# Pipelined expert encoder: gather, gated convolutions, two-map attention, feed-forward

A Trainium2 kernel in raw Bass, and a series of changes to it. Each change is traced through the code, then its result is given.

For each of `NB` blocks the kernel gathers token embeddings, runs six gated convolution layers, normalises, forms queries, keys and values, runs attention for 16 units (two maps of 8 heads), gates the two maps, and finishes with an expert feed-forward part. One loop trip covers 128 steps: the attention of one block is interleaved with the `POST` tasks that finish a block and the `PRE` tasks that prepare the next one, at steps chosen in Python by `plan`. The tensor, scalar, vector and pool engines each run their share of the tasks, while the sync engine issues the loads into the four-slot rings `qst` and `kst`. Each of the first four engines has a `side_sem` that counts its finished tasks; `upto` turns a task name into the count another engine waits for, and finer semaphores such as `s_pv`, `s_st` and `s_max` order the attention steps. At start-up `s_init` and `s_load` order the memsets, the 44 parameter loads and the first use of the buffers.

## The inputs

The reference program's inputs, by name, type and shape:

~~~text
x: int32 [16, 1024]
L0_tok_emb_table: float32 [3750, 128]
L0_tok_W_e2h: float32 [128, 128]
L0_tok_b_e2h: float32 [128]
L0_tok_conv_w: float32 [6, 256, 128, 3]
L0_tok_conv_b: float32 [6, 256]
L0_tok_W_h2e: float32 [128, 128]
L0_tok_b_h2e: float32 [128]
L0_attn_Wq1: float32 [128, 128]
L0_attn_Wk1: float32 [128, 128]
L0_attn_Wq2: float32 [128, 128]
L0_attn_Wk2: float32 [128, 128]
L0_attn_Wv: float32 [128, 128]
L0_attn_Wo: float32 [128, 128]
L0_attn_gw1: float32 [8, 32]
L0_attn_gb1: float32 [32]
L0_attn_gw2: float32 [32, 16]
L0_attn_gb2: float32 [16]
L0_attn_gw3: float32 [16, 1]
L0_attn_gb3: float32 [1]
L0_ffn_ln_g: float32 [128]
L0_ffn_ln_b: float32 [128]
L0_ffn_attn_w: float32 [128, 128]
L0_ffn_attn_b: float32 [128]
L0_ffn_gate_w: float32 [8, 128]
L0_ffn_fc1_w: float32 [8, 512, 128]
L0_ffn_fc1_b: float32 [8, 512]
L0_ffn_fc2_w: float32 [8, 128, 512]
L0_ffn_fc2_b: float32 [8, 128]
L0_ffn_next_w: float32 [128, 128]
L0_ffn_next_b: float32 [128]
~~~

## The kernel

This version passes the check below. Parts that the changes do not touch are left out, as marked.

~~~python
from contextlib import ExitStack
import numpy as np
import concourse.bass as bass
from concourse import mybir
F32 = mybir.dt.float32
BF16 = mybir.dt.bfloat16
I32 = mybir.dt.int32
ALU = mybir.AluOpType
ACT = mybir.ActivationFunctionType
AX = mybir.AxisListType.X
P = 128
L = 1024
T = L // P
H = 8
HD = P // H
VW = HD + 1
U = 2 * H
STEPS = U * T
E = 8
FC = 4
WS = 4
NW = P // WS
LAYERS, TAPS = 6, 3
RING = 4
NPART = 6
KSC = NPART * HD
KST = KSC + 3
Q_PART = (0, 0, 0, 1, 1, 2)
K_PART = (0, 1, 2, 0, 1, 0)
LAG_T = T + 4
LAG_V = LAG_T + 2
CH = 256
NC = L // CH
RES = 0.7071067811865476
EPS = 1e-5
QC = L // 4
def two(kind):
    return [(kind, 0), (kind, 1)]
CONV = [("conv" + half, l, c) for l in range(LAYERS) for c in range(NC) for half in "ag"]
QK = [[("qk", a, w, k) for w in range(2) for k in range(2)] for a in range(2)]
PRE = [("gather",)] + two("embT") + two("e2h") + CONV + two("h2e") + [("ln1",)] + two("xnT") + QK[0] + two("v")
POST = ([("snap",), ("std",), ("win",), ("hid1",), ("hid2",), ("logit",), ("alpha",)] + two("attT") + two("wo")
# ... lines 43 to 45 left out
ENGINES = {
    "msplit": ("pool",), "mrow": ("dve",), "unit": ("dve", "pool"), "vcopy": ("pool",), "hcopy": ("pool",), "snap": ("pool", "act"),
    "std": ("act",),
    "win": ("pe", "dve"), "hid1": ("pe", "dve"), "hid2": ("pe", "dve"), "logit": ("pe", "act", "pool"),
    "alpha": ("pe", "dve", "pool"), "attT": ("pe", "act"), "wo": ("pe", "dve"), "ln2": ("dve", "pool"),
    "ln3": ("dve", "pool"), "nT": ("pe", "act"), "attw": ("pe", "act"), "fc1": ("pe", "act"), "gelu1": ("act",),
    "fc2": ("pe", "act"), "next": ("pe", "dve"), "gelu2": ("act", "pool"), "gather": (), "embT": ("pe", "act"),
    "e2h": ("pe", "act"), "conva": ("pe", "act"), "convg": ("pe", "act", "pool"), "h2e": ("pe", "dve"),
    "ln1": ("dve", "pool"), "xnT": ("pe", "act"), "qk": ("pe", "act", "pool"), "v": ("pe", "dve"),
}
READER = {k: ("dve" if "dve" in v else "act") for k, v in ENGINES.items() if "pe" in v}
COST = {"win": 5, "hid1": 9, "hid2": 9, "logit": 8, "alpha": 3, "attT": 4, "wo": 9, "nT": 4,
        "attw": 7, "fc1": 9, "fc2": 18, "next": 9, "embT": 4, "e2h": 9, "conva": 13, "convg": 13, "h2e": 9, "xnT": 4,
        "qk": 9, "v": 9}
GAP = {("std",): 2, ("win",): 2, ("hid1",): 2, ("hid2",): 2, ("logit",): 2, ("alpha",): 2, ("attT", 0): 3,
       ("wo", 0): 2, ("ln3",): 5, ("nT", 0): 6, ("attw", 0): 2, ("gelu1",): 1, ("fc2", 0): 4, ("next", 0): 2,
       ("embT", 0): 1, ("e2h", 0): 2, ("conva", 0, 0): 2, ("h2e", 1): 3, ("ln1",): 2, ("xnT", 0): 5,
       **{task: 2 for task in QK[0]}}
SLOTS = {"ln1": (2, 3, 4), "ln2": (0, 1, 2, 3, 4), "ln3": (0, 1, 2, 3), "alpha": (0, 1, 2, 3, 4),
         "gelu2": (0, 1, 2, 3, 4), "snap": (0, 1), "hcopy": (0, 1, 2, 3, 4)}
def plan():
    at = {n: [] for n in range(STEPS)}
    for j in range(U):
        at[j * T].append(("mrow", j))
        at[j * T + LAG_V % T - 1].append(("unit", j))
    for n, task in {1: QK[1][0], 3: QK[1][1], 4: ("vcopy", 0), 5: QK[1][2], 9: QK[1][3], 10: ("gather",),
                    14: ("vcopy", 1)}.items():
        at[n].append(task)
    post, pre = [list(POST), T + LAG_V % T + 2], [list(PRE[1:]), T + 6]
    cost = lambda tasks: sum(COST.get(t[0], 0) for t in tasks)
    share = cost(BODY_TASKS) / (STEPS - 2 * T)
    for n in range(STEPS):
        for stage in (post, pre):
            tasks, first = stage
            while tasks and first <= n and n % T in SLOTS.get(tasks[0][0], range(T)):
                task = tasks[0]
                done = cost([t for m in range(n) for t in at[m]])
                on_pe = task[0] in COST
                if on_pe and (cost(at[n]) or stage is pre and done + COST[task[0]] / 2 > share * (n + 1)):
                    break
                at[n].append(tasks.pop(0))
                if task == ("wo", 1):
                    at[n].append(("hcopy",))
                first = n + (GAP.get(tasks[0], 1) if tasks else 0)
            stage[1] = first
    assert not post[0] and not pre[0], (post, pre)
# ... lines 92 to 94 left out
BODY_TASKS = [("mrow", j) for j in range(U)] + [("unit", j) for j in range(U)] + QK[1] + POST + PRE
STEP = plan()
BODY = [task for n in range(STEPS) for task in STEP[n]]
TAIL = [("mrow", 0), ("unit", 0), ("unit", 1)] + POST
PHASES = {"pre": PRE, "body": BODY, "tail": TAIL}
class Side:
    def __init__(self, sems):
        self.sems = sems
    def upto(self, phase, i, eng, task):
        tasks = PHASES[phase]
        n = 0 if task is None else tasks.index(task) + 1
        count = sum(eng in ENGINES[t[0]] for t in tasks[:n])
        if phase == "pre":
            return count
        count += sum(eng in ENGINES[t[0]] for t in PRE)
        return i * sum(eng in ENGINES[t[0]] for t in BODY) + count
def tower_kernel(nc, ids, table, consts, w_e2h, b_e2h, conv_w, conv_b, w_h2e, b_h2e, wq1, wk1, wq2, wk2, wv, wo,
                 gw1, gb1, gw2, gb2, gw3, gb3, ln_g, ln_b, attn_w, attn_b, fc1_w, fc1_b, fc2_w, fc2_b,
                 next_w, next_b, out):
    NB = ids.shape[0] - 1
    with ExitStack() as ctx:
        def sb(name, shape, dt=F32):
            return ctx.enter_context(nc.sbuf_tensor(name, shape, dt))
        def sem(name):
            return ctx.enter_context(nc.semaphore(name))
        ps_s = ctx.enter_context(nc.psum_tensor("ps_s", [P, 2, L], F32))
        ps_t = ctx.enter_context(nc.psum_tensor("ps_t", [P, 2, 512], F32))
        ps_o = ctx.enter_context(nc.psum_tensor("ps_o", [P, 512], F32))
        ps_w = ctx.enter_context(nc.psum_tensor("ps_w", [P, 512], F32))
        cst = sb("cst", [P, P + NW + P])
        ident = cst[:, 0:P]
        win_mean = cst[:, P:P + NW]
        win_rep = cst[0:NW, P + NW:P + NW + P]
        cw = sb("cw", [P, LAYERS, TAPS, 2 * P])
        cb = sb("cb", [P, 2 * LAYERS])
        cb_half = sb("cb_half", [P, 2 * LAYERS])
        we2h, wh2e = sb("we2h", [P, P]), sb("wh2e", [P, P])
        wqk = sb("wqk", [P, 2, 2, P])
        wv_s, wo_s, wattn, wnext = sb("wv_s", [P, P]), sb("wo_s", [P, P]), sb("wattn", [P, P]), sb("wnext", [P, P])
        col = sb("col", [P, 2])
        row = sb("row", [P, 4, P])
        g1 = sb("g1", [H * 8, 2, P])
        g2 = sb("g2", [P, 4 * HD])
        g3 = sb("g3", [4 * HD, 4])
        g1b, g2b = sb("g1b", [P, 1]), sb("g2b", [4 * HD, 1])
        g3b, g3h = sb("g3b", [NW, 1]), sb("g3h", [NW, 1])
        rs_pow = sb("rs_pow", [P, T])
        part = sb("part", [P, 2, 2, 3, L], BF16)
        qst = sb("qst", [KST, RING, L], BF16)
        kst = sb("kst", [KST, RING, L], BF16)
# ... lines 145 to 204 left out
        def wait_side(eng, phase, i, of, task=None):
            eng.wait_ge(side_sem[of], side.upto(phase, i, of, task))
        def wait_bank(eng, phase, i, task):
            tasks = PHASES[phase]
            before = [t for t in tasks[:tasks.index(task)] if t[0] in READER]
            if before:
                wait_side(eng, phase, i, READER[before[-1][0]], before[-1])
            elif phase == "body":
                wait_side(eng, phase, i, "act")
                wait_side(eng, phase, i, "dve")
            elif phase == "tail":
                wait_side(eng, phase, i, "act")
                wait_side(eng, phase, i, "dve")
        def wait_own(eng, phase, i, name, task):
            tasks = PHASES[phase]
            before = [t for t in tasks[:tasks.index(task)] if name in ENGINES[t[0]]]
            if before or phase != "pre":
                wait_side(eng, phase, i, name, before[-1] if before else None)
        def setup_loads(eng):
            n = 0
            pairs = [(cst[:, :], consts), (cw[:, :, :, :], conv_w), (cb[:, :], conv_b), (we2h[:, :], w_e2h),
                     (wh2e[:, :], w_h2e), (wqk[:, 0, 0, :], wq1), (wqk[:, 0, 1, :], wk1), (wqk[:, 1, 0, :], wq2),
                     (wqk[:, 1, 1, :], wk2), (wv_s[:, :], wv), (wo_s[:, :], wo), (wattn[:, :], attn_w),
                     (wnext[:, :], next_w), (col[:, 0:1], b_e2h), (col[:, 1:2], attn_b)]
            for k, b in enumerate((b_h2e, next_b, ln_g, ln_b)):
                pairs.append((row[:, k, :], b.to_broadcast([P, P])))
            for h in range(H):
                pairs.append((g1[8 * h:8 * h + 8, h // 4, 32 * (h % 4):32 * (h % 4) + 32], gw1))
            for j in range(4):
                pairs.append((g2[32 * j:32 * j + 32, HD * j:HD * j + HD], gw2))
                pairs.append((g3[HD * j:HD * j + HD, j:j + 1], gw3))
                pairs.append((g1b[32 * j:32 * j + 32, :], gb1))
                pairs.append((g2b[HD * j:HD * j + HD, :], gb2))
            pairs.append((g3b[:, :], gb3.to_broadcast([NW, 1])))
            for dst, src in pairs:
                eng.dma_start(dst, src).then_inc(s_load, 16)
                n += 1
            return n
        N_LOADS = 15 + 4 + H + 16 + 1
        block = ctx.enter_context(nc.Block())
        @block.sync
        def _(sp):
            def settle():
                sp.nop(nofuse=True)
            sp.wait_ge(s_init, 1)
            assert setup_loads(sp) == N_LOADS
            def load_ids(b):
                sp.dma_start(idx[:, :], ids[b]).then_inc(s_idx, 16)
            def load_unit(u):
                a, h, r = u // H, u % H, u % RING
                for g in range(NPART):
                    for dst, w, c in ((qst, 0, Q_PART[g]), (kst, 1, K_PART[g])):
                        sp.dma_start(dst[HD * g:HD * g + HD, r, :], part[HD * h:HD * h + HD, a, w, c, :])\
                          .then_inc(s_ring[r], 16)
            def store_mrow(phase, i, j):
                wait_side(sp, phase, i, "dve", ("mrow", j))
                settle()
                for b in range(4):
                    sp.dma_start(qst[KSC:KST, (j - 1) % RING, :].rearrange("c (t b q) -> c t b q", t=T, b=4)[:, :, b, :],
                                 mrow[32 * b:32 * b + 3 * T, :]).then_inc(s_mrow, 16)
            def load_expert(phase, i, e):
                wait_side(sp, phase, i, "pe")
                settle()
                wait_side(sp, phase, i, "act")
                settle()
                for dst, src in ((fc1s[:, :], fc1_w[e]), (fc2s[:, :, :], fc2_w[e]), (fc1bs[:, :], fc1_b[e]),
                                 (fc2bs[:, :], fc2_b[e])):
                    sp.dma_start(dst, src).then_inc(s_exw, 16)
            def store_out(phase, i):
                wait_side(sp, phase, i, "pool", ("gelu2",))
                settle()
                sp.dma_start(out[i], z[:, :, :]).then_inc(s_out, 16)
            load_ids(0)
            wait_side(sp, "pre", 0, "pool", QK[0][-1])
            load_unit(0)
            with sp.Fori(0, NB // E) as group, sp.Fori(0, E) as e:
                i = group * E + e
                sp.wait_ge(s_emb, i * (16 * T) + 16 * T)
                settle()
                load_ids(i + 1)
                load_expert("body", i, e)
                for j in range(U):
                    if j:
                        sp.wait_ge(s_st, i * (2 * STEPS) + 2 * (T * (j - 3) + T - 1 + LAG_T) + 2)
                    else:
                        sp.wait_ge(s_exp, i * (2 * STEPS) + 2)
                    settle()
                    if j + 1 in (U // 2, U):
                        wait_side(sp, "body", i, "pool", QK[(j + 1) % U // H][-1])
                        settle()
                    store_mrow("body", i, j)
                    load_unit((j + 1) % U)
                    if ("gelu2",) in sum((STEP[n] for n in range(j * T, j * T + T)), []):
                        store_out("body", i)
            load_expert("tail", NB, 0)
            store_mrow("tail", NB, 0)
            store_out("tail", NB)
            sp.wait_ge(s_out, 16 * (NB + 2))
        @block.tensor
        def _(pe):
            def mm(dst, lhs, rhs, start=True, stop=True, **kw):
                return nc.tensor.matmul(dst, lhs, rhs, start=start, stop=stop, **kw)
            def scores(i, n):
                u, t = n // T, n % T
                if t == 0:
                    pe.wait_ge(s_ring[u % RING], i * (4 * 12 * 16) + 12 * 16 * (u // RING + 1))
                pe.wait_ge(s_min, i * STEPS + n + 1)
                for c in range(2):
                    last = mm(ps_s[:, n % 2, 512 * c:512 * c + 512], qst[0:KSC, u % RING, P * t:P * t + P],
                              kst[0:KSC, u % RING, 512 * c:512 * c + 512])
                last.then_inc(s_scores, 1)
            def scores_t(i, n):
                m = (n - LAG_T) % STEPS
                u, t = m // T, m % T
                if t == 0:
                    pe.wait_ge(s_mrow, i * (U * 64) + 64 * (n // T + 2))
                for c in range(2):
                    pe.wait_ge(s_exp, i * (2 * STEPS) + 2 * n + c + 1)
                    mm(ps_t[:, c, :], kst[:, u % RING, P * t:P * t + P], qst[:, u % RING, 512 * c:512 * c + 512])\
                        .then_inc(s_st, 1)
            def weighted(i, n, count=True):
                m = (n - LAG_V) % STEPS
                h, t = m // T % H, m % T
                if count:
# ... lines 329 to 331 left out
                    if m == 0:
                        wait_side(pe, "body", i, "pool", ("vcopy", 0))
                    if m == 6 * T:
                        wait_side(pe, "body", i, "pool", ("vcopy", 1))
                blocks = exps[:, (n - 2) % RING, :].rearrange("p (t q c) -> p q t c", t=T, q=4)
                for q in range(4):
                    last = mm(ps_o[32 * q:32 * q + 32, 0:QC], v_cur[:, t, VW * h:VW * h + 32],
                              blocks[:, q], start=(t == 0), stop=(t == T - 1))
                if count:
                    last.then_inc(s_pv, 1)
            def turn(src, k):
                for q in range(4):
                    last = nc.tensor.transpose(ps_w[:, P * q:P * q + P], src[:, 4 * k + q, :], ident)
                return last
            def task(phase, i, tk):
# ... lines 347 to 411 left out
                elif kind == "embT":
                    pe.wait_ge(s_emb, (16 * T) if phase == "pre" else (i + 2) * (16 * T))
                    last = turn(emb, tk[1])
                elif kind == "e2h":
# ... lines 416 to 445 left out
                last.then_inc(side_sem["pe"], 1)
            pe.wait_ge(s_load, 16 * N_LOADS)
            pe.wait_ge(s_init, 3)
            for n in range(-((-LAG_V) % T), 0):
                weighted(0, n, count=False)
# ... lines 451 to 472 left out
        def _(act):
            def squares(i, n):
                r, t = n // T % RING, n % T
                if t == 0:
                    wait_side(act, "body", i, "pool", ("unit", n // T - 2) if n // T > 1 else None)
                act.wait_ge(s_max, i * STEPS + n + 1)
                act.wait_ge(s_sq, i * STEPS + n + 1)
                nc.scalar.activation(junk[:, n % 2, :], ps_s[:, n % 2, :], ACT.Exp, bias=negmax[:, r, t:t + 1],
                                     accum_out=sumsq[:, r, t:t + 1]).then_inc(s_sq, 1)
            def exp_t(i, n):
                act.wait_ge(s_pv, i * STEPS + n + 1)
                for c in range(2):
                    act.wait_ge(s_st, i * (2 * STEPS) + 2 * n + c + 1)
                    nc.scalar.activation(exps[:, n % RING, 512 * c:512 * c + 512], ps_t[:, c, :], ACT.Exp,
                                         scale=0.5).then_inc(s_exp, 1)
            def ident_act(dst, src, **kw):
                return nc.scalar.activation(dst, src, ACT.Identity, **kw)
            def copy(dst, src):
                return nc.scalar.activation(dst, src, ACT.Copy)
            def task(phase, i, tk):
# ... lines 493 to 496 left out
                if "pe" in ENGINES[kind]:
                    w("pe", tk)
                if kind == "snap":
                    w("pool", ("unit", 1))
                    last = nc.scalar.activation(gtmp[:, 0, :], dif_all[:, :, :].rearrange("p u t -> p (u t)"),
                                                ACT.Exp, scale=0.5)
                elif kind == "std":
                    w("pool", ("snap",))
                    for a in range(2):
                        last = nc.scalar.activation(
                            gin[:, :, :, 4 * a + 1].rearrange("p t h -> p h t"),
                            gtmp[:, 3, U * T // 2 * a:U * T // 2 * (a + 1)].rearrange("p (h t) -> p h t", h=H),
                            ACT.Sqrt)
                elif kind == "logit":
                    last = nc.scalar.activation(alpha_w[:, 0, :], ps_w[0:NW, 0:T * H], ACT.Tanh, bias=g3h[:, :],
                                                scale=0.5)
                elif kind in ("attT", "nT"):
                    last = copy(chan[:, 512 * tk[1]:512 * tk[1] + 512], ps_w[:, :])
                elif kind == "attw":
                    last = ident_act(xa[:, CH * tk[1]:CH * tk[1] + CH], ps_w[:, 0:CH], bias=col[:, 1:2])
                elif kind == "fc1":
                    _, c, j = tk
                    if (c, j) == (0, 0):
                        act.wait_ge(s_exw, i * 64 + 64)
                    for q in range(2):
                        f = 2 * j + q
                        last = ident_act(hpre[:, f, CH * c:CH * c + CH], ps_w[:, CH * q:CH * q + CH],
                                         bias=fc1bs[:, f:f + 1])
                elif kind == "gelu1":
                    w("act", ("fc1", NC - 1, 1))
                    for f in range(FC):
                        last = nc.scalar.activation(hpre[:, f, :], hpre[:, f, :], ACT.Gelu)
                elif kind == "fc2":
                    last = ident_act(y[:, CH * tk[1]:CH * tk[1] + CH], ps_w[:, 0:CH], bias=fc2bs[:, :])
                elif kind == "gelu2":
                    w("dve", ("next", 1))
# ... lines 533 to 559 left out
                last.then_inc(side_sem["act"], 1)
            act.wait_ge(s_load, 16 * N_LOADS)
            act.wait_ge(s_init, 3)
            nc.scalar.activation(g3h[:, :], g3b[:, :], ACT.Copy, scale=0.5)
            nc.scalar.activation(cb_half[:, :], cb[:, :], ACT.Copy, scale=0.5).then_inc(s_init, 1)
            act.wait_ge(s_init, 4)
            act.sem_inc(s_sq, 2)
            act.sem_inc(s_exp, 2)
# ... lines 568 to 586 left out
        def _(dve):
            pos = {"n": 0, "base": 0}
            def chain(i, ins):
                pos["n"] += 1
                ins.then_inc(s_dchain, 1)
                dve.wait_ge(s_dchain, i * pos["per"] + pos["base"] + pos["n"] if pos["loop"] else pos["base"] + pos["n"])
            def row_max(i, n):
                r, t = n // T % RING, n % T
                if t == 0:
                    wait_side(dve, "body", i, "pool", ("unit", n // T - 2) if n // T > 1 else None)
                dve.wait_ge(s_scores, i * STEPS + n + 1)
                nc.vector.tensor_reduce(negmax[:, r, t:t + 1], ps_s[:, n % 2, :], axis=AX, op=ALU.max, negate=True)\
                    .then_inc(s_max, 1)
            def row_min(i, n):
                r, t = n // T % RING, n % T
                dve.wait_ge(s_sq, i * STEPS + n + 3)
                nc.vector.tensor_reduce(rowmin[:, r, t:t + 1], ps_s[:, n % 2, :], axis=AX, op=ALU.min)\
                    .then_inc(s_min, 1)
            def divide(phase, i, j):
                u = (j - 2) % U
                if j == 2:
                    wait_side(dve, phase, i, "pool", ("snap",))
                dve.wait_ge(s_pv, i * STEPS + T * j + LAG_V % T + 2)
                nc.vector.transpose(o_t[:, :], ps_o[:, 0:QC]).then_inc(s_ot, 1)
                dve.wait_ge(s_ot, i * U + j + 1)
                o = o_t[:, :].rearrange("p (t c) -> p t c", t=T)
                chain(i, nc.vector.reciprocal(recip[:, u, :], o[:, :, HD]))
                nc.vector.tensor_tensor(mean_all[:, u, :], o[:, :, HD], recip[:, u, :], ALU.mult)
                return nc.vector.tensor_tensor(o_all[:, u, :, :], o[:, :, 0:HD],
                                               recip[:, u, :].unsqueeze(2).to_broadcast([P, T, HD]), ALU.mult)
            def moments(i, src, k):
                for t in range(T):
                    last = nc.vector.bn_stats(bn[:, t, :], src[:, t, :])
                chain(i, last)
                dve.nop(nofuse=True)
                for t in range(T):
                    last = nc.vector.bn_aggr(mv[:, k, t, :], bn[:, t, :])
                return last
            def task(phase, i, tk):
                kind = tk[0]
                if "dve" not in ENGINES[kind]:
                    return
                w = lambda of, t: wait_side(dve, phase, i, of, t)
                if "pe" in ENGINES[kind]:
                    w("pe", tk)
                four = ps_w[:, :].rearrange("p (q c) -> p q c", q=4)
                if kind == "mrow":
                    j = tk[1]
                    w("pool", ("msplit", j) if j else None)
                    dve.wait_ge(s_mrow, i * (U * 64) + 64 * (j + 1))
                    last = nc.vector.transpose(mrow[:, :], mparts[:, :, :].rearrange("p c t -> p (c t)"))
                elif kind == "unit":
                    wait_own(dve, phase, i, "dve", tk)
                    last = divide(phase, i, tk[1])
                elif kind == "win":
                    last = nc.vector.tensor_copy(winm[:, :], ps_w[0:H * 8, 0:T * NW])
                elif kind == "hid1":
                    last = nc.vector.tensor_scalar(hid1[:, :, :].rearrange("p g w -> p (g w)"), ps_w[:, :],
                                                   g1b[:, :], 0.0, ALU.add, ALU.max)
                elif kind == "hid2":
                    last = nc.vector.tensor_scalar(hid2[:, :, :].rearrange("p g w -> p (g w)"), ps_w[0:4 * HD, :],
                                                   g2b[:, :], 0.0, ALU.add, ALU.max)
                elif kind == "alpha":
                    last = nc.vector.tensor_copy(alpha_q[:, :], ps_w[:, 0:T * H])
                elif kind == "wo":
# ... lines 652 to 685 left out
            for t in (g1, g2, g3):
                last = nc.vector.memset(t[:].rearrange("p a b -> p (a b)") if len(t.shape) == 3 else t[:, :], 0.0)
            last.then_inc(s_init, 1)
            for t in (negmax, rowmin, sumsq):
                nc.vector.memset(t[:, :, :], 0.0)
# ... lines 691 to 700 left out
            last = nc.vector.memset(kst[KSC:KST, :, :], 1.0)
            last.then_inc(s_init, 1)
            dve.sem_inc(s_min, 2)
            dve.sem_inc(s_out, 16)
            dve.wait_ge(s_load, 16 * N_LOADS)
            dve.wait_ge(s_init, 4)
            for tk in PRE:
                task("pre", 0, tk)
# ... lines 709 to 725 left out
        def _(pool):
            pos = {"n": 0, "base": 0, "loop": False, "per": 0}
            def chain(i, ins):
                pos["n"] += 1
                ins.then_inc(s_pchain, 1)
                pool.wait_ge(s_pchain, i * pos["per"] + pos["base"] + pos["n"] if pos["loop"]
                             else pos["base"] + pos["n"])
            tt = nc.gpsimd.tensor_tensor
            def ts(*args):
                pool.nop(nofuse=True)
                return nc.gpsimd.tensor_scalar(*args)
            def copy(dst, src):
                return ts(dst, src, 1.0, 1.0, ALU.mult, ALU.mult)
            def statistics(phase, i, j):
                u = (j - 2) % U
                r = u % RING
                wait_side(pool, phase, i, "dve", ("unit", j))
                pool.wait_ge(s_sq, i * STEPS + max(T * (j - 2) + T + 2, 2))
                if j == 2:
                    wait_side(pool, phase, i, "act", ("snap",))
                tt(dif_all[:, u, :], rowmin[:, r, :], negmax[:, r, :], ALU.add)
                chain(i, tt(sq_all[:, u, :], sumsq[:, r, :], recip[:, u, :], ALU.mult))
                return tt(sq_all[:, u, :], sq_all[:, u, :], recip[:, u, :], ALU.mult)
            def normalise(i, dst, src, k):
                chain(i, ts(rstd[:, k, :], mv[:, k, :, 1], 1.0, EPS, ALU.mult, ALU.add))
                chain(i, tt(rstd[:, k, :], rstd[:, k, :], rs_pow[:, :], ALU.pow))
                chain(i, tt(dst[:, :, :], src[:, :, :], mv[:, k, :, 0].unsqueeze(2).to_broadcast([P, T, P]),
                            ALU.subtract))
                return tt(dst[:, :, :], dst[:, :, :], rstd[:, k, :].unsqueeze(2).to_broadcast([P, T, P]), ALU.mult)
            def task(phase, i, tk):
                kind = tk[0]
                w = lambda of, t: wait_side(pool, phase, i, of, t)
                if kind == "gather":
                    b = 0 if phase == "pre" else i + 1
                    pool.wait_ge(s_idx, 16 if phase == "pre" else i * 16 + 32)
                    w("pe", None)
                    pool.nop(nofuse=True)
                    for t in range(T):
                        nc.gpsimd.indirect_dma_start(out=emb[:, t, :], out_offset=None, in_=table[:, :],
                                                     in_offset=bass.IndirectOffsetOnAxis(ap=idx[:, t:t + 1], axis=0))\
                            .then_inc(s_emb, 16)
                    return
                if "pool" not in ENGINES[kind]:
                    return
                wait_own(pool, phase, i, "pool", tk)
                if kind == "unit":
# ... lines 772 to 781 left out
                elif kind == "vcopy":
# ... lines 783 to 786 left out
                    else:
                        pool.wait_ge(s_pv, i * STEPS + LAG_V - 1 + 3)
                        last = copy(v_cur[:, :, 6 * VW:H * VW], v_next[:, :, 6 * VW:])
                elif kind == "hcopy":
                    w("dve", ("wo", 1))
                    last = copy(h_cur[:, :, :], h_next[:, :, :])
                elif kind == "snap":
# ... lines 794 to 800 left out
                    def feature(f, fn):
                        for a in range(2):
                            last = fn(gin[:, :, :, 4 * a + f].rearrange("p t h -> p h t"), a)
                        return last
                    def of(src, a):
                        return src[:, H * a:H * a + H, :]
                    def of2(k, a):
                        return gtmp[:, k, U * T // 2 * a:U * T // 2 * (a + 1)].rearrange("p (h t) -> p h t", h=H)
# ... lines 809 to 815 left out
                    last = feature(3, lambda dst, a: tt(dst, of2(0, a), of(recip, a), ALU.mult))
                elif kind == "logit":
                    w("act", tk)
                    last = ts(alpha_w[:, 1, :], alpha_w[:, 0, :], 0.5, 0.5, ALU.mult, ALU.add)
                elif kind == "alpha":
                    w("dve", tk)
                    flat = lambda t: t[:, :, :].rearrange("p t (h d) -> p (t h) d", h=H)
                    chain(i, tt(flat(att), flat(odif), alpha_q[:, :].unsqueeze(2).to_broadcast([P, T * H, HD]),
                                ALU.mult))
                    last = tt(flat(att), flat(att), flat(o2), ALU.add)
                elif kind == "ln2":
                    w("dve", tk)
                    last = normalise(i, x2, h2, 0)
                elif kind == "ln3":
                    w("dve", tk)
                    w("pe", ("attT", 1))
                    chain(i, normalise(i, att, x2, 1))
                    chain(i, tt(att[:, :, :], att[:, :, :], row[:, 2, :].unsqueeze(1).to_broadcast([P, T, P]),
                                ALU.mult))
                    last = tt(att[:, :, :], att[:, :, :], row[:, 3, :].unsqueeze(1).to_broadcast([P, T, P]), ALU.add)
                elif kind == "gelu2":
                    w("act", tk)
                    last = tt(z[:, :, :], z[:, :, :], h2[:, :, :], ALU.add)
                elif kind == "convg":
                    _, l, c = tk
                    w("act", tk)
                    x_in = xc[:, l % 2, 1 + CH * c:1 + CH * c + CH]
                    x_out = xc[:, (l + 1) % 2, 1 + CH * c:1 + CH * c + CH]
                    ts(ctmp[:, 3, :], x_in, RES, 1.0, ALU.mult, ALU.mult)
                    chain(i, tt(ctmp[:, 0, :], ug[:, c % 2, :], va[:, c % 2, :], ALU.mult))
                    chain(i, tt(ctmp[:, 1, :], ctmp[:, 0, :], va[:, c % 2, :], ALU.add))
                    chain(i, ts(ctmp[:, 2, :], ctmp[:, 1, :], 0.5, RES, ALU.mult, ALU.mult))
                    last = tt(x_out, ctmp[:, 2, :], ctmp[:, 3, :], ALU.add)
                elif kind == "ln1":
                    w("dve", tk)
                    last = normalise(i, xn, h_next, 2)
                elif kind == "qk":
                    _, a, which, k = tk
                    w("act", tk)
                    dst = part[:, a, which, :, 512 * k:512 * k + 512]
                    chain(i, copy(dst[:, 0, :], stage[:, k, :]))
                    chain(i, tt(srest, stage[:, k, :], dst[:, 0, :], ALU.subtract))
                    chain(i, copy(dst[:, 1, :], srest))
                    last = tt(dst[:, 2, :], srest, dst[:, 1, :], ALU.subtract)
                last.then_inc(side_sem["pool"], 1)
            for t in (v_next, v_cur, h_cur):
                nc.gpsimd.memset(t[:, :, :], 0.0)
            nc.gpsimd.memset(mparts[:, :, :], 0.0)
            last = nc.gpsimd.memset(o_all[:, :, :, :], 0.0)
            chain(0, last)
            pool.wait_ge(s_load, 16 * N_LOADS)
            for t in (v_next, v_cur):
                last = nc.gpsimd.memset(t[:, :, 0:H * VW].rearrange("p t (h c) -> p t h c", c=VW)[:, :, :, HD:VW],
                                        1.0)
            last.then_inc(s_init, 1)
            pool.sem_inc(s_pv, 2)
            pool.wait_ge(s_init, 4)
            for tk in PRE:
                task("pre", 0, tk)
            per = 0
            for tk in BODY:
                per += {"msplit": 3, "unit": 1, "snap": 4, "alpha": 1, "ln2": 3, "ln3": 5, "convg": 3, "ln1": 3, "qk": 3}.get(tk[0], 0)
            pos.update(loop=True, base=pos["n"], n=0, per=per)
            with pool.Fori(0, NB // E) as group, pool.Fori(0, E) as e:
                i = group * E + e
                for n in range(STEPS):
                    for tk in STEP[n]:
                        task("body", i, tk)
            assert pos["n"] == pos["per"], pos
            pos.update(n=0)
            for tk in TAIL:
                task("tail", NB, tk)
def _constants():
    c = np.zeros((P, P + NW + P), np.float32)
    c[:, 0:P] = np.eye(P)
    for q in range(P):
        c[q, P + q // WS] = 1.0 / WS
        c[q // WS, P + NW + q] = 1.0
    return c
def kernel(**inputs):
# ... lines 896 to 899 left out
    ids = np.zeros((nb + 1, P, T), np.int32)
    ids[:nb] = a["x"].reshape(nb, T, P).transpose(0, 2, 1)
    f = {k[3:]: v for k, v in a.items() if k.startswith("L0_")}
    before = [(e - 1) % E for e in range(E)]
    arrays = {
        "ids": ids, "table": f["tok_emb_table"], "consts": _constants(),
        "w_e2h": f["tok_W_e2h"], "b_e2h": f["tok_b_e2h"].reshape(P, 1),
        "conv_w": f["tok_conv_w"].transpose(2, 0, 3, 1),
        "conv_b": f["tok_conv_b"].reshape(2 * LAYERS, P).T,
        "w_h2e": f["tok_W_h2e"], "b_h2e": f["tok_b_h2e"].reshape(1, P),
        "wq1": f["attn_Wq1"], "wk1": f["attn_Wk1"], "wq2": f["attn_Wq2"], "wk2": f["attn_Wk2"],
        "wv": f["attn_Wv"], "wo": f["attn_Wo"],
        "gw1": f["attn_gw1"], "gb1": f["attn_gb1"].reshape(-1, 1), "gw2": f["attn_gw2"],
        "gb2": f["attn_gb2"].reshape(-1, 1), "gw3": f["attn_gw3"], "gb3": f["attn_gb3"].reshape(1, 1),
        "ln_g": f["ffn_ln_g"].reshape(1, P), "ln_b": f["ffn_ln_b"].reshape(1, P),
        "attn_w": f["ffn_attn_w"].T, "attn_b": f["ffn_attn_b"].reshape(P, 1),
        "fc1_w": f["ffn_fc1_w"].transpose(0, 2, 1)[before],
        "fc1_b": f["ffn_fc1_b"].reshape(E, FC, P).transpose(0, 2, 1)[before],
        "fc2_w": f["ffn_fc2_w"].reshape(E, P, FC, P).transpose(0, 3, 2, 1)[before],
        "fc2_b": f["ffn_fc2_b"].reshape(E, P, 1)[before],
        "next_w": f["ffn_next_w"].T, "next_b": f["ffn_next_b"].reshape(1, P),
    }
    nc = _bacc.Bacc("TRN2", target_bir_lowering=False, num_devices=1)
    feed, args = {}, {}
    for name, v in arrays.items():
        v = np.ascontiguousarray(v)
        feed[f"in_{name}"] = v
        args[name] = nc.dram_tensor(f"in_{name}", v.shape, mybir.dt.from_np(v.dtype), kind="ExternalInput").ap()
    store = nc.dram_tensor("out_dram", (nb + 1, T, P, P), F32, kind="ExternalOutput").ap()
# ... lines 929 to 932 left out
~~~

## The check

Each version is built for the chip and then run in the instruction-level simulator with its race detector on. The run must end, and the outputs must be finite and agree with the reference within bounds. A version can fail by a data race (a PSUM bank conflict among them), a semaphore race, a deadlock, NaN or inf, wrong values, a read of memory that it has not written, or a refusal by the build. The simulator fills memory that was never written with NaN and refuses most reads of bytes that still belong to an earlier tile.

## Change 1, to the kernel above

~~~diff
--- before.py
+++ after.py
@@ -867,7 +867,8 @@
             for t in (v_next, v_cur):
                 last = nc.gpsimd.memset(t[:, :, 0:H * VW].rearrange("p t (h c) -> p t h c", c=VW)[:, :, :, HD:VW],
                                         1.0)
-            last.then_inc(s_init, 1)
+            pool.wait_ge(s_load, 16 * N_LOADS)
+            pool.sem_inc(s_init, 1)
             pool.sem_inc(s_pv, 2)
             pool.wait_ge(s_init, 4)
             for tk in PRE:
~~~

The change replaces the `s_init` increment attached to the last `v_next`/`v_cur` memset with a second wait on `s_load` and a separate `pool.sem_inc(s_init, 1)`. Two things are to be checked: whether the ones columns of `v_cur` are written before the raised `s_init` lets `weighted` read them, and whether `s_load` can reach `16 * N_LOADS` without needing this `s_init` increment.

`last` is the ones memset of `v_cur`, the second pass of `for t in (v_next, v_cur)`. The `chain` above it waits for the `o_all` memset, which is issued earlier, so it says nothing about the ones memsets. `pool.sem_inc(s_init, 1)` is attached to no engine instruction. The Trainium skill's page "PSUM — Partial Sum Buffer" states that a sequencer instruction waits only until earlier instructions are dispatched, not until they complete.

`s_init` reaches 3 from the vector engine's two increments and this one, since the scalar engine waits for 3 before it adds its own. The tensor engine waits for 3 and then runs `weighted(0, n, count=False)`. For n = -2, m is 112, which is head 6: it reads 32 columns of `v_cur` from `6 * VW`, the ones column `6 * VW + 16` among them.

`s_load` needs 44 × 16 = 704 from loads that the sync engine issues after the vector engine's first increment. The pool engine already waited for 704 before these memsets, so the repeated wait passes and orders nothing. The matmul can read `v_cur` while its memset is still writing.

Verdict: it fails with a data race.

Result: the version failed with a data race.

~~~text
RaceCondition: Single-core race (core 0)
READ(v_cur) without proper synchronization with prior op WRITE(v_cur) which is Pool instruction #11, but this READ is only synchronized with Pool instructions through #9.
Prior Instruction I-8436 :  PL Memset out=[dt.float32@v_cur_set+16:[[1208, 128], [151, 8], [17, 8]]] mode=Const constant=1065353216 
Current Instruction I-599 :  PE Matmult wait:S[s_init]>=3 out=[dt.float32@ps_o_set:[[512, 32], [1, 256]]] in=[dt.float32@exps_set:[[4096, 128], [128, 8], [1, 32]], dt.float32@v_cur_set+102:[[1208, 128], [1, 32]]] start_tensor_calc=True stop_tensor_calc=False tile_size=(128, 32) tile_position=(0, 0) 
~~~

## Change 2, to the kernel above

~~~diff
--- before.py
+++ after.py
@@ -68,10 +68,10 @@
     for j in range(U):
         at[j * T].append(("mrow", j))
         at[j * T + LAG_V % T - 1].append(("unit", j))
-    for n, task in {1: QK[1][0], 3: QK[1][1], 4: ("vcopy", 0), 5: QK[1][2], 9: QK[1][3], 10: ("gather",),
+    for n, task in {0: QK[1][0], 2: QK[1][1], 3: ("vcopy", 0), 5: QK[1][2], 8: QK[1][3], 9: ("gather",),
                     14: ("vcopy", 1)}.items():
         at[n].append(task)
-    post, pre = [list(POST), T + LAG_V % T + 2], [list(PRE[1:]), T + 6]
+    post, pre = [list(POST), T + LAG_V % T + 2], [list(PRE[1:]), T + 8]
     cost = lambda tasks: sum(COST.get(t[0], 0) for t in tasks)
     share = cost(BODY_TASKS) / (STEPS - 2 * T)
     for n in range(STEPS):
~~~

The change places four of the fixed entries in `plan`, namely three `QK[1]` tasks and the first `vcopy`, and also the gather, one step earlier, and starts the `pre` stage two steps later. Two things are to be checked: whether `plan` still places every `PRE` task within `STEPS`, and whether `("vcopy", 0)` writes `v_cur` only after every `weighted` read of the heads it replaces.

`PRE` costs 730 and `QK[1]` 36. The printed index ranges (`fc1` four by two, `attw` and `fc2` four, `nT` and `next` two) give `POST` 29 matmul tasks costing 258, so `share` is 1024 / 112. A step holds one matmul task. From step 16, 23 of the 48 convolutions fit beside `POST` by step 72; later the pace test binds and admits the last one, with 931 done, at step 102: 937.5 against 941.7. `h2e` takes 103 and 106, `ln1` 108, `xnT` 113 and 114, `QK[0]` 116 to 122, `v` 123 and 124, all below 128.

`s_pv` starts at 2 and gains one per counted `weighted`, so step n leaves `i * STEPS` + n + 3. `divide` for `("unit", 15)` waits for `i * STEPS` + 128, which is step 125, m = 111, the last tile of head 5. `statistics` makes the pool engine wait for that unit at step 125, ahead of step 3 of the next trip. Steps 126 to 13 read heads 6 and 7, the columns of `("vcopy", 1)`. Head 0 waits at `m == 0` for `("vcopy", 0)`.

Verdict: it passes the check.

Result: the version passed the check.

## Change 3, to the kernel above

~~~diff
--- before.py
+++ after.py
@@ -57,7 +57,7 @@
 COST = {"win": 5, "hid1": 9, "hid2": 9, "logit": 8, "alpha": 3, "attT": 4, "wo": 9, "nT": 4,
         "attw": 7, "fc1": 9, "fc2": 18, "next": 9, "embT": 4, "e2h": 9, "conva": 13, "convg": 13, "h2e": 9, "xnT": 4,
         "qk": 9, "v": 9}
-GAP = {("std",): 2, ("win",): 2, ("hid1",): 2, ("hid2",): 2, ("logit",): 2, ("alpha",): 2, ("attT", 0): 3,
+GAP = {("std",): 5, ("win",): 2, ("hid1",): 2, ("hid2",): 2, ("logit",): 2, ("alpha",): 2, ("attT", 0): 3,
        ("wo", 0): 2, ("ln3",): 5, ("nT", 0): 6, ("attw", 0): 2, ("gelu1",): 1, ("fc2", 0): 4, ("next", 0): 2,
        ("embT", 0): 1, ("e2h", 0): 2, ("conva", 0, 0): 2, ("h2e", 1): 3, ("ln1",): 2, ("xnT", 0): 5,
        **{task: 2 for task in QK[0]}}
~~~

The change raises the `GAP` entry of `("std",)` from 2 to 5, so `plan` places `std` and the `POST` tasks behind it later. Two things are to be checked: whether `plan` still places every `POST` and `PRE` task within `STEPS`, and whether buffers used by both stages, such as `h_next` between `hcopy` and `h2e`, are still read before they are overwritten.

`post` begins at step 16, so `snap` takes 16 and `std`, now five behind, 21. `win`, `hid1`, `hid2` and `logit` take 23, 25, 27 and 29. `alpha` is due at 31, but 31 % 8 = 7 is not in its `SLOTS`, so it takes 32. `attT` takes 35 and 36, `wo` 38 and 39. The remaining kinds follow at their gaps and `SLOTS`: `ln2` 40, `ln3` 48, `nT` from 54, `attw` from 57, `fc1` from 61, `fc2` from 73, `next` from 78, `gelu2` 80. `PRE` fills the free steps; its pace test admits the last convolution at 102, `h2e` at 103 and 106, and `v` at 123 and 124, below 128.

`hcopy` is appended in the step of `("wo", 1)`, 39. `wait_own` makes pool tasks finish in `BODY` order, so the pool count through `("unit", 5)`, step 45, includes it. The vector engine's `row_max` at step 56 waits for that count, long before `h2e` refills `h_next`. In the next trip `w("dve", ("wo", 1))` counts that `h2e`, so `hcopy` reads the new rows.

Verdict: it passes the check.

Result: the version passed the check.

## Change 4, to the kernel above

~~~diff
--- before.py
+++ after.py
@@ -636,7 +636,6 @@
                     dve.wait_ge(s_mrow, i * (U * 64) + 64 * (j + 1))
                     last = nc.vector.transpose(mrow[:, :], mparts[:, :, :].rearrange("p c t -> p (c t)"))
                 elif kind == "unit":
-                    wait_own(dve, phase, i, "dve", tk)
                     last = divide(phase, i, tk[1])
                 elif kind == "win":
                     last = nc.vector.tensor_copy(winm[:, :], ps_w[0:H * 8, 0:T * NW])
@@ -863,11 +862,11 @@
             nc.gpsimd.memset(mparts[:, :, :], 0.0)
             last = nc.gpsimd.memset(o_all[:, :, :, :], 0.0)
             chain(0, last)
-            pool.wait_ge(s_load, 16 * N_LOADS)
             for t in (v_next, v_cur):
                 last = nc.gpsimd.memset(t[:, :, 0:H * VW].rearrange("p t (h c) -> p t h c", c=VW)[:, :, :, HD:VW],
                                         1.0)
             last.then_inc(s_init, 1)
+            pool.wait_ge(s_load, 16 * N_LOADS)
             pool.sem_inc(s_pv, 2)
             pool.wait_ge(s_init, 4)
             for tk in PRE:
~~~

The change removes `wait_own` before `divide` in the vector engine's `unit` task and moves the pool's `s_load` wait behind its `s_init` increment. Two things are to be checked: whether each `divide` overwrites `o_t` only after the previous unit's reads of it, in `TAIL` as in `BODY`, and whether every engine released by `s_init` waits on `s_load` before using loaded data.

`TAIL` lists `("unit", 0)` directly before `("unit", 1)`. In `divide` the vector engine waits for the transpose through `s_ot` and for the reciprocal through `chain`; the two `tensor_tensor` reads of `o_t` after them are not waited for. For j = 1 only `s_pv`, raised by the tensor engine, stands before the transpose that rewrites `o_t`. That is a fault, but it lies behind the whole loop.

The tensor, scalar, vector and pool engines each still wait for 16 × 44 = 704 on `s_load` before `PRE`, so the second place holds.

`s_init` itself breaks first, at start-up. The sync engine waits for 1 and then runs `setup_loads`. The vector engine's first increment marks `g1`, `g2` and `g3` as zeroed. Before the change the pool engine's increment stood behind 704, which only loads issued after that wait can supply. Now its own memsets and one `chain` are all that precede it. It can take `s_init` from 0 to 1, the sync engine proceeds, and the zeroing can wipe loaded `gw1` blocks.

Verdict: it fails with a semaphore race.

Result: the version failed with a semaphore race.

~~~text
SemaphoreRace: Pool (I-8385) increments semaphore 101:s_init from 1 to 2 and is not ordered after SP (I-53)'s wait for it >= 1, which can be met by DVE (I-6980) (incremented it to 1) and also by this update: on hardware the wait may pass after either.
~~~

## Change 5, to the kernel above

~~~diff
--- before.py
+++ after.py
@@ -636,7 +636,6 @@
                     dve.wait_ge(s_mrow, i * (U * 64) + 64 * (j + 1))
                     last = nc.vector.transpose(mrow[:, :], mparts[:, :, :].rearrange("p c t -> p (c t)"))
                 elif kind == "unit":
-                    wait_own(dve, phase, i, "dve", tk)
                     last = divide(phase, i, tk[1])
                 elif kind == "win":
                     last = nc.vector.tensor_copy(winm[:, :], ps_w[0:H * 8, 0:T * NW])
@@ -868,6 +867,7 @@
                 last = nc.gpsimd.memset(t[:, :, 0:H * VW].rearrange("p t (h c) -> p t h c", c=VW)[:, :, :, HD:VW],
                                         1.0)
             last.then_inc(s_init, 1)
+            pool.wait_ge(s_load, 16 * N_LOADS)
             pool.sem_inc(s_pv, 2)
             pool.wait_ge(s_init, 4)
             for tk in PRE:
~~~

The change removes `wait_own` before `divide` in the vector engine's `unit` task and adds a second pool wait on `s_load` after the `s_init` increment. Two things are to be checked: whether the repeated `s_load` wait can always be met, and whether each `divide` overwrites `o_t` only after the previous unit's reads of it, in `TAIL` as in `BODY`.

`N_LOADS` is 15 + 4 + 8 + 16 + 1 = 44, so both pool waits ask `s_load` for 704. The first stands before the ones memsets and is unchanged. When it has passed, the second asks for nothing more, and the `s_init` increment is still attached to `last`. That place holds.

In `divide` the transpose writes `o_t` and raises `s_ot`, which is waited for. The reciprocal is waited for through `chain`. Two `tensor_tensor` instructions then read `o_t`, for `mean_all` and `o_all`; within the task only its closing increment of `side_sem["dve"]` covers them, and `wait_own` was the line that waited for it. In `BODY` units are 8 steps apart, but `TAIL` lists `("unit", 0)` directly before `("unit", 1)`. For j = 1 `divide` skips the `j == 2` wait, waits for `s_pv` at `i * STEPS` + 16, which the tensor engine raises, and transposes into `o_t`.

The Trainium skill's page "VectorE: DVE Perf Modes" calls the flush between Vector instructions a start-to-start gap, not a data-visibility fence. So no wait orders unit 1's write of `o_t` behind unit 0's `mean_all` read.

Verdict: it fails with a data race.

Result: the version failed with a data race.

~~~text
RaceCondition: Single-core race (core 0)
WRITE(o_t) without proper synchronization with prior op READ(o_t) which is DVE instruction #6479, but this WRITE is only synchronized with DVE instructions through #6478.
Prior Instruction I-8311 : DVE TensorTensor wait:S[s_dchain]>=307 out=[dt.float32@mean_all_set+112:[[128, 128], [1, 8]]] in=[dt.float32@o_t_set+16:[[256, 128], [32, 8]], dt.float32@recip_set+112:[[128, 128], [1, 8]]] op=AluOpType.mult 
Current Instruction I-8314 : DVE StreamTranspose wait:S[s_pv]>=2064 out=[dt.float32@o_t_set:[[256, 128], [1, 256]]] in=[dt.float32@ps_o_set:[[512, 128], [1, 256]]]  update:S[s_ot]++1
~~~

## Change 6, on top of change 3

~~~diff
--- before.py
+++ after.py
@@ -131,8 +131,8 @@
         we2h, wh2e = sb("we2h", [P, P]), sb("wh2e", [P, P])
         wqk = sb("wqk", [P, 2, 2, P])
         wv_s, wo_s, wattn, wnext = sb("wv_s", [P, P]), sb("wo_s", [P, P]), sb("wattn", [P, P]), sb("wnext", [P, P])
-        col = sb("col", [P, 2])
-        row = sb("row", [P, 4, P])
+        col = sb("col", [P, 4])
+        row = sb("row", [P, 2, P])
         g1 = sb("g1", [H * 8, 2, P])
         g2 = sb("g2", [P, 4 * HD])
         g3 = sb("g3", [4 * HD, 4])
@@ -225,8 +225,9 @@
             pairs = [(cst[:, :], consts), (cw[:, :, :, :], conv_w), (cb[:, :], conv_b), (we2h[:, :], w_e2h),
                      (wh2e[:, :], w_h2e), (wqk[:, 0, 0, :], wq1), (wqk[:, 0, 1, :], wk1), (wqk[:, 1, 0, :], wq2),
                      (wqk[:, 1, 1, :], wk2), (wv_s[:, :], wv), (wo_s[:, :], wo), (wattn[:, :], attn_w),
-                     (wnext[:, :], next_w), (col[:, 0:1], b_e2h), (col[:, 1:2], attn_b)]
-            for k, b in enumerate((b_h2e, next_b, ln_g, ln_b)):
+                     (wnext[:, :], next_w), (col[:, 0:1], b_e2h), (col[:, 1:2], attn_b),
+                     (col[:, 2:3], ln_g), (col[:, 3:4], ln_b)]
+            for k, b in enumerate((b_h2e, next_b)):
                 pairs.append((row[:, k, :], b.to_broadcast([P, P])))
             for h in range(H):
                 pairs.append((g1[8 * h:8 * h + 8, h // 4, 32 * (h % 4):32 * (h % 4) + 32], gw1))
@@ -240,7 +241,7 @@
                 eng.dma_start(dst, src).then_inc(s_load, 16)
                 n += 1
             return n
-        N_LOADS = 15 + 4 + H + 16 + 1
+        N_LOADS = 17 + 2 + H + 16 + 1
         block = ctx.enter_context(nc.Block())
         @block.sync
         def _(sp):
@@ -289,10 +290,10 @@
                     else:
                         sp.wait_ge(s_exp, i * (2 * STEPS) + 2)
                     settle()
+                    store_mrow("body", i, j)
                     if j + 1 in (U // 2, U):
                         wait_side(sp, "body", i, "pool", QK[(j + 1) % U // H][-1])
                         settle()
-                    store_mrow("body", i, j)
                     load_unit((j + 1) % U)
                     if ("gelu2",) in sum((STEP[n] for n in range(j * T, j * T + T)), []):
                         store_out("body", i)
@@ -510,8 +511,11 @@
                 elif kind == "logit":
                     last = nc.scalar.activation(alpha_w[:, 0, :], ps_w[0:NW, 0:T * H], ACT.Tanh, bias=g3h[:, :],
                                                 scale=0.5)
-                elif kind in ("attT", "nT"):
+                elif kind == "attT":
                     last = copy(chan[:, 512 * tk[1]:512 * tk[1] + 512], ps_w[:, :])
+                elif kind == "nT":
+                    last = ident_act(chan[:, 512 * tk[1]:512 * tk[1] + 512], ps_w[:, :], scale=col[:, 2:3],
+                                     bias=col[:, 3:4])
                 elif kind == "attw":
                     last = ident_act(xa[:, CH * tk[1]:CH * tk[1] + CH], ps_w[:, 0:CH], bias=col[:, 1:2])
                 elif kind == "fc1":
@@ -749,9 +753,9 @@
             def normalise(i, dst, src, k):
                 chain(i, ts(rstd[:, k, :], mv[:, k, :, 1], 1.0, EPS, ALU.mult, ALU.add))
                 chain(i, tt(rstd[:, k, :], rstd[:, k, :], rs_pow[:, :], ALU.pow))
-                chain(i, tt(dst[:, :, :], src[:, :, :], mv[:, k, :, 0].unsqueeze(2).to_broadcast([P, T, P]),
-                            ALU.subtract))
-                return tt(dst[:, :, :], dst[:, :, :], rstd[:, k, :].unsqueeze(2).to_broadcast([P, T, P]), ALU.mult)
+                for t in range(T):
+                    last = ts(dst[:, t, :], src[:, t, :], mv[:, k, t, 0:1], rstd[:, k, t:t + 1], ALU.subtract, ALU.mult)
+                return last
             def task(phase, i, tk):
                 kind = tk[0]
                 w = lambda of, t: wait_side(pool, phase, i, of, t)
@@ -829,10 +833,7 @@
                 elif kind == "ln3":
                     w("dve", tk)
                     w("pe", ("attT", 1))
-                    chain(i, normalise(i, att, x2, 1))
-                    chain(i, tt(att[:, :, :], att[:, :, :], row[:, 2, :].unsqueeze(1).to_broadcast([P, T, P]),
-                                ALU.mult))
-                    last = tt(att[:, :, :], att[:, :, :], row[:, 3, :].unsqueeze(1).to_broadcast([P, T, P]), ALU.add)
+                    last = normalise(i, att, x2, 1)
                 elif kind == "gelu2":
                     w("act", tk)
                     last = tt(z[:, :, :], z[:, :, :], h2[:, :, :], ALU.add)
@@ -841,11 +842,10 @@
                     w("act", tk)
                     x_in = xc[:, l % 2, 1 + CH * c:1 + CH * c + CH]
                     x_out = xc[:, (l + 1) % 2, 1 + CH * c:1 + CH * c + CH]
-                    ts(ctmp[:, 3, :], x_in, RES, 1.0, ALU.mult, ALU.mult)
-                    chain(i, tt(ctmp[:, 0, :], ug[:, c % 2, :], va[:, c % 2, :], ALU.mult))
-                    chain(i, tt(ctmp[:, 1, :], ctmp[:, 0, :], va[:, c % 2, :], ALU.add))
-                    chain(i, ts(ctmp[:, 2, :], ctmp[:, 1, :], 0.5, RES, ALU.mult, ALU.mult))
-                    last = tt(x_out, ctmp[:, 2, :], ctmp[:, 3, :], ALU.add)
+                    chain(i, ts(ctmp[:, 0, :], ug[:, c % 2, :], 1.0, 0.5, ALU.add, ALU.mult))
+                    chain(i, tt(ctmp[:, 1, :], ctmp[:, 0, :], va[:, c % 2, :], ALU.mult))
+                    chain(i, tt(ctmp[:, 2, :], ctmp[:, 1, :], x_in, ALU.add))
+                    last = ts(x_out, ctmp[:, 2, :], RES, 1.0, ALU.mult, ALU.mult)
                 elif kind == "ln1":
                     w("dve", tk)
                     last = normalise(i, xn, h_next, 2)
@@ -874,7 +874,7 @@
                 task("pre", 0, tk)
             per = 0
             for tk in BODY:
-                per += {"msplit": 3, "unit": 1, "snap": 4, "alpha": 1, "ln2": 3, "ln3": 5, "convg": 3, "ln1": 3, "qk": 3}.get(tk[0], 0)
+                per += {"msplit": 3, "unit": 1, "snap": 4, "alpha": 1, "ln2": 2, "ln3": 2, "convg": 3, "ln1": 2, "qk": 3}.get(tk[0], 0)
             pos.update(loop=True, base=pos["n"], n=0, per=per)
             with pool.Fori(0, NB // E) as group, pool.Fori(0, E) as e:
                 i = group * E + e
@@ -911,7 +911,7 @@
         "wv": f["attn_Wv"], "wo": f["attn_Wo"],
         "gw1": f["attn_gw1"], "gb1": f["attn_gb1"].reshape(-1, 1), "gw2": f["attn_gw2"],
         "gb2": f["attn_gb2"].reshape(-1, 1), "gw3": f["attn_gw3"], "gb3": f["attn_gb3"].reshape(1, 1),
-        "ln_g": f["ffn_ln_g"].reshape(1, P), "ln_b": f["ffn_ln_b"].reshape(1, P),
+        "ln_g": f["ffn_ln_g"].reshape(P, 1), "ln_b": f["ffn_ln_b"].reshape(P, 1),
         "attn_w": f["ffn_attn_w"].T, "attn_b": f["ffn_attn_b"].reshape(P, 1),
         "fc1_w": f["ffn_fc1_w"].transpose(0, 2, 1)[before],
         "fc1_b": f["ffn_fc1_b"].reshape(E, FC, P).transpose(0, 2, 1)[before],
~~~

The change applies `ln_g` and `ln_b` in `nT`, fuses `normalise` into per-tile `ts` calls, reorders the `convg` arithmetic, and moves `store_mrow` ahead of the `QK` wait. Two things are to be checked: whether `normalise` reads finished `mv` and `rstd` with `s_pchain` counts matching `per`, and whether every consumer of `att` after `ln3` gets `ln_g` and `ln_b` once, per channel.

`normalise` chains two instructions, the variance plus `EPS` and the power, so `rstd` is finished before the eight per-tile `ts` calls read it; `w("dve", tk)` covers `mv`. `ln1`, `ln2` and `ln3` therefore add 2 each to `s_pchain`, and `convg` still chains 3, which are the numbers in `per`. The Trainium skill's page "GPSIMD Engine Reference" has each core take instructions in turn and an instruction complete when all eight are done, so the increment on the last tile covers the other seven. `convg` still computes (0.5 (`ug` + 1) `va` + `x_in`) `RES`.

`ln3` previously applied `row[:, 2, :]` and `row[:, 3, :]` along the last axis of `att`, the channel. `turn` puts that axis on the partitions of `ps_w`, and `nT` scales by `col[:, 2:3]` and adds `col[:, 3:4]`, one value per channel, once. `attT`, ahead of `ln3`, keeps the plain `copy`. The loads number 17 + 2 + 8 + 16 + 1 = 44, and the scalar engine waits for all. `store_mrow` stays behind the `s_st` wait (`s_exp` for j = 0), and the `QK` wait still precedes `load_unit`, which reads `part`.

Verdict: it passes the check.

Result: the version passed the check.
